# Transformer layer: rotary attention, two layer norms, block-rounded SiLU-gated feed-forward

A Trainium2 kernel in raw Bass, and a series of changes to it. Each change is traced through the code, then its result is given.

The kernel transposes the feed-forward weights, then projects q, k and v in 16 chunks, applies the rotary tables and splits q and k into three bf16 parts. Attention follows over 64 heads: PE forms score tiles in a ring of four PSUM banks, vector takes row maxima, scalar applies Exp, and PE accumulates the value product in bank 7. The tail runs 64 token tiles of 128 rows through projection, first norm, block rounding, gate and up, SiLU, rounding, down projection and second norm. In each `run_steps` loop, step s runs every stage `(lag, fn)` on tile s - lag, in the order of the list. Every engine has its own instruction stream, and only the semaphore counts written by hand order one engine against another.

## The inputs

The reference program's inputs, by name, type and shape:

~~~text
L0_attn_x: float32 [4, 2048, 256]
L0_attn_sin: float32 [1369, 16]
L0_attn_cos: float32 [1369, 16]
L0_attn_w_qkv: float32 [256, 768]
L0_attn_b_qkv: float32 [768]
L0_attn_w_proj: float32 [256, 256]
L0_attn_b_proj: float32 [256]
L0_ffn_w_gate: float32 [704, 256]
L0_ffn_w_up: float32 [704, 256]
L0_ffn_w_down: float32 [256, 704]
~~~

## The kernel

This version passes the check below. Parts that the changes do not touch are left out, as marked.

~~~python
from contextlib import ExitStack
import concourse.bass as bass
from concourse import mybir
F32 = mybir.dt.float32
BF16 = mybir.dt.bfloat16
I32 = mybir.dt.int32
ALU = mybir.AluOpType
ACT = mybir.ActivationFunctionType
AX = mybir.AxisListType
P = 128
B, N, C = 4, 2048, 256
H, DH = 16, 16
HALF = DH // 2
G = B * H
ROPE = 1369
PRE = N - ROPE
FF = 704
FH = FF // 2
BLK = 16
CT = C // P
CHUNK = 512
CHUNKS = N // CHUNK
NCH = B * CHUNKS
KT = N // P
TILES = B * KT
SCALE = 0.25
EPS = 1e-5
PARTS = 3
STACK = 6 * DH
ROWS = STACK + PARTS
UNROLL = 4
FK = [(0, 128), (128, 128), (256, FH - 256)]
BELOW = 1.0 + 2.0 ** -22
ROUND = 1.5 * 2.0 ** 22
EXPONENT = 0x7F800000
TILES_S = KT * CHUNKS
S_BANKS, T_BANKS, O_BANK = 4, 3, 7
AHEAD = 4
RING = []
for _i in range(TILES_S):
    RING.append(("s", _i, 0))
    if _i == AHEAD - 1:
        RING.append(("m", CHUNKS - 1, -1))
    elif _i % 16 == AHEAD - 1:
        RING.append(("m", _i // 16 - 1, 0))
VAR_STEPS = 6
LN_STEPS = 6
class Turn:
    def __init__(self, eng, i):
        self.eng, self.i, self.products = eng, i, {}
    def __mul__(self, k):
        if k not in self.products:
            self.products[k] = self.eng.snap(self.i * k)
        return self.products[k]
class At:
    def __init__(self, i, c):
        self.i, self.c, self.u = i, c, c % UNROLL
    def times(self, k, plus=0):
        return self.i * (UNROLL * k) + (self.c * k + plus)
    def back(self, steps):
        return At(self.i, self.c - steps)
    def static(self, c):
        return isinstance(self.i, int) and self.c == c
    def quad(self, k, plus=0):
        return self.i * k + (self.c // UNROLL * k + plus)
def wait_after(eng, sem, value):
    if not isinstance(value, int) or value > 0:
        eng.wait_ge(sem, value)
def run_steps(eng, total, stages):
    longest = max(lag for lag, _ in stages)
    first = -(-(longest + UNROLL) // UNROLL) * UNROLL
    last = total // UNROLL * UNROLL
    def straight(s):
        for lag, fn in stages:
            if 0 <= s - lag < total:
                fn(At(0, s - lag))
    if last - first < UNROLL:
        first = last = total + longest
    for s in range(first):
        straight(s)
    if last > first:
        with eng.Fori(0, (last - first) // UNROLL) as register:
            i = Turn(eng, register)
            for u in range(UNROLL):
                for lag, fn in stages:
                    fn(At(i, first + u - lag))
        for s in range(last, total + longest):
            straight(s)
def ring_place(kind, i):
    return next(q for q, (k, j, _) in enumerate(RING) if (k, j) == (kind, i))
def t_bank(i):
    return S_BANKS + (i % T_BANKS if i < TILES_S - 1 else 1)
def before_in_bank(i):
    d = 1
    while t_bank((i - d) % TILES_S) != t_bank(i):
        d += 1
    return d
def each_head(eng, first, fn):
    turns = (G - first) // UNROLL
    for g in range(first):
        fn(At(0, g))
    with eng.Fori(0, turns) as register:
        i = Turn(eng, register)
        for j in range(UNROLL):
            fn(At(i, first + j))
    for g in range(first + turns * UNROLL, G):
        fn(At(0, g))
def layer_kernel(nc, x, xT, sinT, cosT, w_qk, w_v, b_qk, b_v, w_proj, b_proj, w_gate, w_up, w_down, eye, out):
    nc.disable_value_cache = True
    ctx = ExitStack()
    with ctx:
        def sb(name, shape, dt=F32):
            return ctx.enter_context(nc.sbuf_tensor(name, shape, dt))
        def sem(name):
            return ctx.enter_context(nc.semaphore(name))
        qk_dram = nc.dram_tensor("qk_parts", (B, 4, PARTS, 2, 8, HALF, N), BF16, kind="Internal").ap()
        qk_heads = qk_dram.rearrange("b (m k) j s h d t -> (b m) k j s h d t", k=2)
        att_dram = nc.dram_tensor("att", (G, DH + 1, N), F32, kind="Internal").ap()
        inv_dram = nc.dram_tensor("inverse_sums", (G, N), F32, kind="Internal").ap()
        ps = ctx.enter_context(nc.psum_tensor("ps", [P, 8, 512], F32))
# ... lines 121 to 132 left out
        def carve():
            at = [0]
            def take(words, pattern=None, dt=F32, **dims):
                a = arena[:, at[0]:at[0] + words]
                at[0] += words
                assert at[0] <= arena_words
                if dt != F32:
                    a = a.bitcast(dt)
                return a.rearrange(pattern, **dims) if pattern else a
            return take
# ... lines 143 to 154 left out
        WB = (6 * C + 6 * C + 2 * FF) // BLK
# ... lines 156 to 219 left out
        LEFT = FF - 5 * P
        block = ctx.enter_context(nc.Block())
        @block.sync
        def _(sp):
# ... lines 224 to 226 left out
            sp.dma_start(wd_n, w_down.rearrange("(r p) f -> p r f", p=P)).then_inc(wffn_in, 16)
            sp.dma_start(ident[:, :], eye).then_inc(ident_in, 16)
            sp.dma_start(wqk, w_qk.rearrange("(c p) n -> p c n", p=P)).then_inc(wa_in, 16)
            sp.dma_start(wv, w_v.rearrange("(c p) n -> p c n", p=P)).then_inc(wa_in, 16)
# ... lines 231 to 239 left out
            def load_x(n):
                wait_after(sp, v_psum, n.times(2, -2))
                sp.dma_start(xt[n.u % 2], xT.rearrange("(c p) t -> p c t", p=P)[:, :, bass.ds(n.times(CHUNK), CHUNK)]
                             ).then_inc(xt_in[n.u % 2], 16)
            def store_parts(n):
                sp.wait_ge(parts_ready, n.times(1, 1))
                for j in range(PARTS):
                    dst = qk_dram[n.quad(1)].rearrange("m j s h d t -> j (s h d) m t")
                    sp.dma_start(dst[j, :, :, n.u * CHUNK:(n.u + 1) * CHUNK], part[n.u % 2][:, j]
                                 ).then_inc(parts_out[n.u % 2], 16)
            run_steps(sp, NCH, [(0, load_x), (3, store_parts)])
            for p in range(2):
                sp.wait_ge(parts_out[p], 16 * PARTS * NCH // 2)
            def load_stack(bm, h8):
                slot = h8 % 4
                for i, j in enumerate((0, 0, 0, 1, 1, 2)):
                    sp.dma_start(qs[slot][DH * i:DH * i + DH, :], qk_heads[bm, 0, j, :, h8]).then_inc(slot_in[slot], 16)
                for i, n in ((0, 3), (3, 2), (5, 1)):
                    sp.dma_start(ks[slot][DH * i:DH * i + DH * n, :], qk_heads[bm, 1, 0:n, :, h8]
                                 ).then_inc(slot_in[slot], 16)
            def head(bm, c):
                g = bm * 8 + c if isinstance(bm, int) else G // 2
                g1, g2, g3, bm4 = (k if isinstance(bm, int) else sp.snap(k) for k in (
                    bm * 8 + (c - 1), bm * 8 + (c - 2), bm * 8 + (c - 3), bm + (c + 4) // 8))
                if 1 <= g <= G:
                    sp.wait_ge(o_out, bm * 8 + c)
                    for qb in range(CHUNKS):
                        sp.dma_start(att_dram[g1, :, qb * CHUNK:(qb + 1) * CHUNK],
                                     ost[(c - 1) % 2][32 * qb:32 * qb + DH + 1, :]).then_inc(o_store[(c - 1) % 2], 16)
                if 2 <= g <= G + 1:
                    if g >= 6:
                        sp.wait_ge(inv_out[(c - 2) % 4], bm * 32 + 16 * ((c - 6) // 4 + 1))
                    sp.wait_ge(o_store[c % 2], bm * (64 * CHUNKS) + 16 * CHUNKS * ((c - 2) // 2 + 2))
                    sp.dma_start(sum_t[(c - 2) % 4], att_dram[g2, DH, :].rearrange("(p t) -> p t", p=P)
                                 ).then_inc(sum_in[(c - 2) % 4], 16)
                if g >= 3:
                    sp.wait_ge(inverted, bm * 8 + (c - 2))
                    sp.dma_start(inv_dram[g3].rearrange("(p t) -> p t", p=P), sum_t[(c - 3) % 4]
                                 ).then_inc(inv_out[(c - 3) % 4], 16)
                if g < G - 4:
                    sp.wait_ge(t_psum, bm * (8 * TILES_S) + (c + 1) * TILES_S)
                    load_stack(bm4, (c + 4) % 8)
            for h8 in range(4):
                load_stack(0, h8)
            for c in range(8):
                head(0, c)
            with sp.Fori(1, G // 8 - 1) as bm:
                for c in range(8):
                    head(bm, c)
            for c in range(8):
                head(G // 8 - 1, c)
            att_v = att_dram.rearrange("(b g) r t -> b g r t", b=B)
            inv_v = inv_dram.rearrange("(b g) t -> b g t", b=B)
            def load_tile(b, q, c):
                if not isinstance(q, int):
                    sp.wait_ge(y_done, b * KT + q * 4 + (c - 3))
                for ct in range(CT):
                    heads, tokens = slice(ct * 8, ct * 8 + 8), bass.ds(q * (4 * P) + c * P, P)
                    sp.dma_start(at_r[c][:, ct], att_v[b, heads, 0:DH, tokens]).then_inc(c_in[c], 16)
                    sp.dma_start(sm_r[c][:, ct], inv_v[b, heads, tokens].unsqueeze(1).broadcast_to([8, DH, P])
                                 ).then_inc(c_in[c], 16)
                sp.dma_start(xr_r[c], x[bass.ds(b * N + q * (4 * P) + c * P, P), :]).then_inc(c_in[c], 16)
# ... lines 302 to 317 left out
        def _(pe):
# ... lines 319 to 321 left out
            for nat in (wg_n, wu_n):
                for ct in range(CT):
                    for r0, nr in ((0, 4), (4, 2)):
                        wait_after(pe, wt_out, n - 3)
                        for r in range(r0, r0 + nr):
                            rows = min(P, FF - r * P)
                            mm = nc.tensor.transpose(ps[:, n % 4, (r - r0) * P:(r - r0) * P + rows],
                                                     nat[0:rows, r, ct * P:ct * P + P], ident[0:rows, 0:rows])
                        mm.then_inc(wt_psum, 1)
                        n += 1
            for hf in range(2):
                for r in range(CT):
                    wait_after(pe, wt_out, n - 3)
                    for j, (f0, nf) in enumerate(FK):
                        mm = nc.tensor.transpose(ps[0:nf, n % 4, j * P:j * P + P],
                                                 wd_n[:, r, hf * FH + f0:hf * FH + f0 + nf], ident[:, :])
                    mm.then_inc(wt_psum, 1)
                    n += 1
            pe.wait_ge(wt_out, 12)
            pe.wait_ge(wa_in, 64)
            def project(n):
                p = n.u % 2
                pe.wait_ge(xt_in[p], n.quad(32, 16 * (n.u // 2 + 1)))
                for m in range(4):
                    wait_after(pe, qk_out, n.times(4, m - 3))
                    for c in range(CT):
                        mm = nc.tensor.matmul(ps[:, m, :], wqk[:, c, m * P:(m + 1) * P], xt[p][:, c],
                                              start=(c == 0), stop=(c == CT - 1))
                    mm.then_inc(qk_psum, 1)
                for v in range(2):
                    wait_after(pe, v_out, n.times(2, v - 1))
                    for t in range(2):
                        for c in range(CT):
                            mm = nc.tensor.matmul(ps[:, 4 + v, t * C:(t + 1) * C],
                                                  xt[p][:, c, (2 * v + t) * P:(2 * v + t + 1) * P], wv[:, c],
                                                  start=(c == 0), stop=(c == CT - 1))
                    mm.then_inc(v_psum, 1)
            run_steps(pe, NCH, [(0, project)])
            pe.wait_ge(b_const, 2)
            pe.wait_ge(prep, 5)
            pe.wait_ge(qk_out, 4 * NCH)
            pe.wait_ge(v_out, 2 * NCH)
            def ring_free(g, q):
                back = q - S_BANKS
                if g.static(0) and back >= 0 and RING[back][2] < 0:
                    back -= S_BANKS
                if g.static(G):
                    back -= S_BANKS
                if g.static(0) and back < 0:
                    return
                kind, i, head_off = RING[back]
                h = g.back((1 if back < 0 else 0) - head_off)
                if kind == "s":
                    pe.wait_ge(s_done, h.times(TILES_S, i + 1))
                else:
                    pe.wait_ge(mt_out, h.times(CHUNKS, i + 1))
            def s_tile(g, i):
                if i == 0:
                    pe.wait_ge(slot_in[g.u], g.quad(144, 144))
                q = ring_place("s", i)
                ring_free(g, q)
                qt, kc = i // CHUNKS, i % CHUNKS
                nc.tensor.matmul(ps[:, q % S_BANKS, :], qs[g.u][0:STACK, qt * P:(qt + 1) * P],
                                 ks[g.u][0:STACK, kc * CHUNK:(kc + 1) * CHUNK],
                                 start=True, stop=True).then_inc(s_psum, 1)
            def m_tile(g, r):
                pe.wait_ge(m_split, g.times(CHUNKS, r + 1))
                q = ring_place("m", r)
                ring_free(g.back(RING[q][2]), q)
                bank = ps[96:99, q % S_BANKS, :].bitcast(BF16)
                for t in range(4):
                    mm = nc.tensor.transpose(bank[:, t * P:(t + 1) * P], mp[g.u % 2][:, 4 * r + t, 0:PARTS], ident16[:, :])
                mm.then_inc(mt_psum, 1)
            def t_tile(g, kb, qb):
                i = kb * CHUNKS + qb
                if kb == 0:
                    pe.wait_ge(mt_out, g.times(CHUNKS, qb + 1))
                wait_after(pe, p_ready, g.times(TILES_S, i - before_in_bank(i) + 1))
                nc.tensor.matmul(ps[:, t_bank(i), :], ks[g.u][0:ROWS, kb * P:(kb + 1) * P],
                                 qs[g.u][0:ROWS, qb * CHUNK:(qb + 1) * CHUNK],
                                 start=True, stop=True).then_inc(t_psum, 1)
            def pv(g, kb):
                if kb == 0:
                    pe.wait_ge(v_staged, g.times(1, 1))
                    wait_after(pe, o_out, g.times(1))
                pe.wait_ge(p_ready, g.times(TILES_S, CHUNKS * (kb + 1)))
                for qb in range(CHUNKS):
                    mm = nc.tensor.matmul(ps[32 * qb:32 * qb + 32, O_BANK, :], vs[g.u % 2][:, kb, :],
                                          pt[kb % 2][:, qb * CHUNK:(qb + 1) * CHUNK],
                                          start=(kb == 0), stop=(kb == KT - 1))
                mm.then_inc(pv_step, 1)
            def head(g):
                nxt, after = g.back(-1), g.back(-2)
                for kb in range(KT):
                    for qb in range(CHUNKS):
                        t_tile(g, kb, qb)
                        i = kb * CHUNKS + qb + AHEAD
                        if i < TILES_S and not g.static(G - 1):
                            s_tile(nxt, i)
                        elif i >= TILES_S and not g.static(G - 1) and not g.static(G - 2):
                            s_tile(after, i - TILES_S)
                    if kb % 4 == 3 and not g.static(G - 1):
                        m_tile(nxt, kb // 4)
                    if kb:
                        pv(g, kb - 1)
                    elif not g.static(0):
                        pv(g.back(1), KT - 1)
            for kind, i, head_off in RING:
                if kind == "s":
                    s_tile(At(0, 0), i)
                elif not head_off:
                    m_tile(At(0, 0), i)
            for i in range(AHEAD):
                s_tile(At(0, 1), i)
            m_tile(At(0, 0), CHUNKS - 1)
            each_head(pe, 1, head)
            pv(At(0, G - 1), KT - 1)
            pe.wait_ge(wp_in, 32)
            pe.wait_ge(o_out, G)
            pe.wait_ge(s_done, G * TILES_S)
            def proj(n):
                pe.wait_ge(att_n, n.times(1, 1))
                wait_after(pe, y_done, n.times(1))
                for ct in range(CT):
                    mm = nc.tensor.matmul(ps[:, 0, 0:C], at_r[n.u][:, ct], wp[:, ct], start=(ct == 0), stop=(ct == CT - 1))
                mm.then_inc(proj_psum, 1)
            def xT_tile(n):
                pe.wait_ge(xh_done, n.times(1, 1))
                wait_after(pe, hT_out, n.times(2, -4))
                for ct in range(CT):
                    mm = nc.tensor.transpose(ps[:, 1, ct * P:(ct + 1) * P], xh_r[n.u][:, ct * P:(ct + 1) * P], ident[:, :])
                mm.then_inc(xhT_psum, 1)
            def gate_up(n):
                pe.wait_ge(xhT_out, n.times(1, 1))
                for hf in range(2):
                    wait_after(pe, h_done, n.times(2, hf - 1))
                    for ct in range(CT):
                        for w, bank in ((wgT, 2 + 2 * hf), (wuT, 3 + 2 * hf)):
                            mm = nc.tensor.matmul(ps[:, bank, 0:FH], xhT_r[n.u % 2][:, ct], w[:, ct, hf * FH:(hf + 1) * FH],
                                                  start=(ct == 0), stop=(ct == CT - 1))
                    mm.then_inc(gu_psum, 1)
            def hT_tile(n):
                for hf, bank in enumerate((6, 1)):
                    pe.wait_ge(hq_done, n.times(2, hf + 1))
                    wait_after(pe, hT_out, n.times(2, hf - 1))
                    if hf and not (isinstance(n.i, int) and n.c + 2 >= TILES):
                        pe.wait_ge(xhT_out, n.times(1, 3))
                    for j, (f0, nf) in enumerate(FK):
                        mm = nc.tensor.transpose(ps[0:nf, bank, j * P:(j + 1) * P],
                                                 hh_r[n.u][:, hf * FH + f0:hf * FH + f0 + nf], ident[:, :])
                    mm.then_inc(hT_psum, 1)
            def down(n):
                wait_after(pe, y2_done, n.times(1))
                pe.wait_ge(hT_out, n.times(2, 2))
                for k in range(6):
                    nf = FK[k % 3][1]
                    mm = nc.tensor.matmul(ps[:, 7, 0:C], hT_r[n.u % 2][0:nf, k], wdT[0:nf, k],
                                          start=(k == 0), stop=(k == 5))
                mm.then_inc(dn_psum, 1)
            run_steps(pe, TILES, [(7, xT_tile), (2, proj), (9, hT_tile), (7, gate_up), (9, down)])
        @block.scalar
        def _(act):
            n = 0
            for wT in (wgT, wuT):
                for ct in range(CT):
                    for c0, c1 in ((0, 4 * P), (4 * P, FF)):
                        act.wait_ge(wt_psum, n + 1)
                        nc.scalar.activation(wT[:, ct, c0:c1], ps[:, n % 4, 0:c1 - c0], ACT.Copy).then_inc(wt_out, 1)
                        n += 1
            for hf in range(2):
                for r in range(CT):
                    act.wait_ge(wt_psum, n + 1)
                    nc.scalar.activation(wdT[:, 3 * hf:3 * hf + 2, r * P:(r + 1) * P],
                                         ps[:, n % 4, 0:2 * P].rearrange("p (j t) -> p j t", j=2), ACT.Copy)
                    nf = FK[2][1]
                    nc.scalar.activation(wdT[0:nf, 3 * hf + 2, r * P:(r + 1) * P], ps[0:nf, n % 4, 2 * P:3 * P],
                                         ACT.Copy).then_inc(wt_out, 1)
                    n += 1
            act.wait_ge(wa_in, 64)
            act.wait_ge(prep, 4)
            act.wait_ge(wt_out, 12)
            def qk_out_of_psum(n):
                p = n.u % 2
                wait_after(act, t1_done, n.times(1, -1))
                for m in range(4):
                    act.wait_ge(qk_psum, n.times(4, m + 1))
                    nc.scalar.activation(q_f[p][:, m], ps[:, m, :], ACT.Identity, bias=bqk[:, m:m + 1],
                                         scale=1.0 if m % 2 else SCALE).then_inc(qk_out, 1)
                act.wait_ge(qk_out, n.times(4, 4))
                wait_after(act, qr_done, n.times(1, -1))
                for a, b in ((0, 64), (64, 0)):
                    nc.scalar.activation(rot[p][a:a + 64], q_f[p][b:b + 64], ACT.Copy).then_inc(rot_ready, 1)
            run_steps(act, NCH, [(0, qk_out_of_psum)])
            act.sem_inc(o_store[0], 16 * CHUNKS)
            act.sem_inc(o_store[1], 16 * CHUNKS)
            def maxima(g, r):
                bank = ring_place("m", r) % S_BANKS
                act.wait_ge(mt_psum, g.times(CHUNKS, r + 1))
                nc.scalar.activation(qs[g.u][96:99, r * CHUNK:(r + 1) * CHUNK],
                                     ps[96:99, bank, :].bitcast(BF16)[:, 0:CHUNK], ACT.Copy).then_inc(mt_out, 1)
            def out_of_psum(g):
                act.wait_ge(pv_step, g.times(KT, KT))
                act.wait_ge(o_store[g.u % 2], g.quad(32 * CHUNKS, 16 * CHUNKS * (g.u // 2 + 1)))
                nc.scalar.activation(ost[g.u % 2], ps[:, O_BANK, :], ACT.Copy).then_inc(o_out, 1)
            def head(g):
                for kb in range(KT):
                    wait_after(act, pv_step, g.times(KT, kb - 1))
                    for qb in range(CHUNKS):
                        i = kb * CHUNKS + qb
                        act.wait_ge(t_psum, g.times(TILES_S, i + 1))
                        nc.scalar.activation(pt[kb % 2][:, qb * CHUNK:(qb + 1) * CHUNK],
                                             ps[:, t_bank(i), :], ACT.Exp).then_inc(p_ready, 1)
                        if not g.static(0) and kb == 1 and qb == 0:
                            out_of_psum(g.back(1))
                    if kb % 4 == 3 and not g.static(G - 1):
                        maxima(g.back(-1), kb // 4)
            for r in range(CHUNKS):
                maxima(At(0, 0), r)
            each_head(act, 1, head)
            out_of_psum(At(0, G - 1))
            def norm1(n):
                act.wait_ge(ln1_step, n.quad(LN_STEPS, LN_STEPS))
                wait_after(act, y2_done, n.times(1, -3))
                nc.scalar.activation(x1_r[n.u], y_r[n.u], ACT.Identity, bias=shift1[:, n.u:n.u + 1],
                                     scale=rstd1[:, n.u:n.u + 1]).then_inc(x1_done, 1)
            def norm2(n):
                act.wait_ge(ln2_step, n.quad(LN_STEPS, LN_STEPS))
                wait_after(act, out_st[n.u], n.quad(16))
                nc.scalar.activation(o_r[n.u], y2_r[n.u], ACT.Identity, bias=shift2[:, n.u:n.u + 1],
                                     scale=rstd2[:, n.u:n.u + 1]).then_inc(o_done, 1)
            def store_out(n):
                act.wait_ge(o_done, n.times(1, 1))
                act.dma_start(out[bass.ds(n.times(P), P), :], o_r[n.u]).then_inc(out_st[n.u], 16)
            def xT_out(n):
                act.wait_ge(xhT_psum, n.times(1, 1))
                wait_after(act, gu_psum, n.times(2, -2))
                nc.scalar.activation(xhT_r[n.u % 2], ps[:, 1, 0:C].rearrange("p (c t) -> p c t", c=CT),
                                     ACT.Copy).then_inc(xhT_out, 1)
            def hT_out_of_psum(n):
                wait_after(act, dn_psum, n.times(1, -1))
                for hf, bank in enumerate((6, 1)):
                    act.wait_ge(hT_psum, n.times(2, hf + 1))
                    nf = FK[2][1]
                    nc.scalar.activation(hT_r[n.u % 2][:, 3 * hf:3 * hf + 2], ps[:, bank, 0:2 * P]
                                         .rearrange("p (k t) -> p k t", k=2), ACT.Copy)
                    nc.scalar.activation(hT_r[n.u % 2][0:nf, 3 * hf + 2], ps[0:nf, bank, 2 * P:3 * P],
                                         ACT.Copy).then_inc(hT_out, 1)
            def silu(n):
                wait_after(act, h_done, n.times(2, -2))
                for hf in range(2):
                    act.wait_ge(gu_psum, n.times(2, hf + 1))
                    nc.scalar.activation(e_r[n.u % 2][:, hf * FH:(hf + 1) * FH], ps[:, 2 + 2 * hf, 0:FH], ACT.Silu
                                         ).then_inc(e_done, 1)
            def std(n, step, var, sd, done):
                if n.u == 3:
                    act.wait_ge(step, n.quad(VAR_STEPS, VAR_STEPS))
                    nc.scalar.activation(sd, var, ACT.Sqrt).then_inc(done, 1)
            run_steps(act, TILES, [
                (14, norm2), (6, norm1), (7, xT_out), (9, hT_out_of_psum), (7, silu),
                (2, lambda n: std(n, var1_step, var1, std1, std1_done)),
                (10, lambda n: std(n, var2_step, var2, std2, std2_done)), (14, store_out)])
            for c in range(4):
                act.wait_ge(out_st[c], 16 * TILES // 4)
        @block.vector
        def _(dve):
            def quantise(jobs):
                def v(a):
                    return a.rearrange("p (b e) -> p b e", e=BLK)
                def bc(a, blocks):
                    return a.unsqueeze(2).broadcast_to([P, blocks, BLK])
                for k in range(1, 9):
                    for x, xn, m, am, sc, inv, step, at, blocks in jobs:
                        if k > 1:
                            dve.wait_ge(step, at({3: 1, 4: 2}.get(k, k - 1)))
                        if k == 1:
                            ins = nc.vector.tensor_reduce(am, v(x), AX.X, ALU.max, apply_absolute_value=True)
                        elif k == 2:
                            ins = nc.vector.tensor_scalar(inv, am, BELOW / 6.0, 1e-12 * BELOW, ALU.mult, ALU.max)
                        elif k == 3:
                            ins = nc.vector.tensor_scalar(sc, am, 1.0 / 6.0, 1e-12, ALU.mult, ALU.max)
                        elif k == 4:
                            ins = nc.vector.reciprocal(inv, inv)
                        elif k == 5:
                            ins = nc.vector.tensor_tensor(v(xn), v(x), bc(inv, blocks), ALU.mult)
                        elif k == 6:
                            ins = nc.vector.tensor_scalar(m.bitcast(I32), xn.bitcast(I32), EXPONENT, None, ALU.bitwise_and)
                        elif k == 7:
                            ins = nc.vector.tensor_scalar(m, m, 1.0, ROUND, ALU.max, ALU.mult)
                        else:
                            ins = nc.vector.tensor_tensor(xn, xn, m, ALU.add)
                        ins.then_inc(step, 1)
# ... lines 613 to 622 left out
            dve.wait_ge(tab_in, 64)
            nc.vector.tensor_scalar(sin_t[0:64, PRE:N], sin_t[0:64, PRE:N], -1.0, None, ALU.mult).then_inc(prep, 1)
            dve.wait_ge(wa_in, 64)
            nc.vector.tensor_scalar(bqk[:, 0:4:2], bqk[:, 0:4:2], SCALE, None, ALU.mult).then_inc(prep, 1)
            dve.wait_ge(ident_in, 16)
            nc.vector.tensor_copy(ident16[:, :], ident[:, :]).then_inc(prep, 1)
            dve.wait_ge(prep, 5)
            def times_cos(n):
                p = n.u % 2
                dve.wait_ge(qk_out, n.times(4, 4))
                wait_after(dve, parts_ready, n.times(1, -1))
                nc.vector.tensor_tensor(rop[p], q_f[p], cos_t[:, n.u * CHUNK:(n.u + 1) * CHUNK].unsqueeze(1)
                                        .broadcast_to([P, 4, CHUNK]), ALU.mult).then_inc(t1_done, 1)
            def rope_and_first_part(n):
                p = n.u % 2
                dve.wait_ge(rotsin, n.times(1, 1))
                dve.wait_ge(t1_done, n.times(1, 1))
                nc.vector.tensor_tensor(rop[p], rop[p], rot[p], ALU.add).then_inc(qr_done, 1)
                dve.wait_ge(qr_done, n.times(1, 1))
                wait_after(dve, parts_out[p], n.quad(32 * PARTS, 16 * PARTS * (n.u // 2)))
                nc.vector.tensor_copy(part[p][:, 0], rop[p]).then_inc(p1_done, 1)
            def other_parts(n):
                p = n.u % 2
                dve.wait_ge(r1_done, n.times(1, 1))
                nc.vector.tensor_copy(part[p][:, 1], rop[p]).then_inc(p2_done, 1)
                dve.wait_ge(p2_done, n.times(1, 1))
                nc.vector.tensor_tensor(part[p][:, 2], rop[p], part[p][:, 1], ALU.subtract).then_inc(parts_ready, 1)
            def v_out_of_psum(n):
                for v in range(2):
                    dve.wait_ge(v_psum, n.times(2, v + 1))
                    k0 = n.u * 4 + 2 * v
                    base = n.quad(H * KT * DH)
                    dst = v_all[:, bass.ds(base, H * KT * DH)].rearrange("p (h t d) -> p t h d", h=H, t=KT)
                    nc.vector.tensor_tensor(dst[:, k0:k0 + 2], ps[:, 4 + v, :].rearrange("p (t h d) -> p t h d", t=2, h=H),
                                            bv_bc.rearrange("p (h d) -> p h d", h=H).unsqueeze(1)
                                            .broadcast_to([P, 2, H, DH]), ALU.add).then_inc(v_out, 1)
            run_steps(dve, NCH, [(2, other_parts), (0, times_cos), (0, v_out_of_psum), (1, rope_and_first_part)])
            def maxima(g):
                for i in range(TILES_S):
                    qt, kc = i // CHUNKS, i % CHUNKS
                    dve.wait_ge(s_psum, g.times(TILES_S, i + 1))
                    nc.vector.tensor_reduce(mx[g.u % 2][:, qt, kc:kc + 1], ps[:, ring_place("s", i) % S_BANKS, :], AX.X,
                                            ALU.max).then_inc(s_done, 1)
                    if i % 16 == 15:
                        dve.wait_ge(s_done, g.times(TILES_S, i + 1))
                        r = i // 16
                        nc.vector.tensor_reduce(nm[g.u % 2][:, 4 * r:4 * r + 4], mx[g.u % 2][:, 4 * r:4 * r + 4], AX.X,
                                                ALU.max, negate=True).then_inc(neg_max, 1)
                    if i == 47 and not (isinstance(g.i, int) and g.c < 3):
                        invert_sums(g.back(3))
            def invert_sums(g):
                dve.wait_ge(sum_in[g.u], g.quad(16, 16))
                nc.vector.reciprocal(sum_t[g.u], sum_t[g.u]).then_inc(inverted, 1)
# ... lines 676 to 680 left out
            def variance(n, bn, sums, var, in_bn, step):
                if n.u != 3:
                    return
                at = lambda k: n.quad(VAR_STEPS, k)
                dve.wait_ge(in_bn, n.times(1, 1))
# ... lines 686 to 694 left out
            def inverse_std(n, sums, var, sd, r, shift, done, step, used):
                if n.u != 3:
                    return
                at = lambda k: n.quad(LN_STEPS, k)
                def link(k, ins):
                    ins.then_inc(step, 1)
                    dve.wait_ge(step, at(k))
                dve.wait_ge(done, n.quad(1, 1))
                wait_after(dve, used, n.times(1, -3))
                link(1, nc.vector.reciprocal(sd, sd))
                link(2, nc.vector.tensor_tensor(ln_t, sd, sd, ALU.mult))
                link(3, nc.vector.tensor_tensor(ln_t, ln_t, var, ALU.mult))
                link(4, nc.vector.tensor_scalar(ln_t, ln_t, -0.5, 1.5, ALU.mult, ALU.add))
                link(5, nc.vector.tensor_tensor(r, sd, ln_t, ALU.mult))
                nc.vector.scalar_tensor_tensor(out=shift, in0=sums, scalar=-0.5, in1=r,
                                               op0=ALU.mult, op1=ALU.mult).then_inc(step, 1)
            def residual1(n):
                dve.wait_ge(proj_psum, n.times(1, 1))
                dve.wait_ge(xb_done, n.times(1, 1))
                wait_after(dve, x1_done, n.times(1, -3))
                nc.vector.tensor_tensor(y_r[n.u], ps[:, 0, 0:C], xr_r[n.u], ALU.add).then_inc(y_done, 1)
                dve.wait_ge(y_done, n.times(1, 1))
                nc.vector.bn_stats(bn1[:, n.u], y_r[n.u]).then_inc(y_step, 1)
                variance(n, bn1, sum1, var1, y_step, var1_step)
            def residual2(n):
                dve.wait_ge(dn_psum, n.times(1, 1))
                wait_after(dve, o_done, n.times(1, -3))
                nc.vector.tensor_tensor(y2_r[n.u], ps[:, 7, 0:C], x1_r[n.u], ALU.add).then_inc(y2_done, 1)
                dve.wait_ge(y2_done, n.times(1, 1))
                nc.vector.bn_stats(bn2[:, n.u], y2_r[n.u]).then_inc(y2_step, 1)
                variance(n, bn2, sum2, var2, y2_step, var2_step)
            def job_x(n):
                p = n.u % 2
                dve.wait_ge(x1_done, n.times(1, 1))
                wait_after(dve, xhT_psum, n.times(1, -3))
                wait_after(dve, xh_done, n.times(1, -1))
                return (x1_r[n.u], xh_r[n.u], xm_r[p], x_am[p], x_sc[p], x_inv[p], xq_step, lambda k: n.times(8, k), C // BLK)
            def job_h(n):
                p = n.u % 2
                wait_after(dve, hq_done, n.times(2, -2))
                dve.wait_ge(h_done, n.times(2, 2))
                return (hh_r[n.u], hh_r[n.u], hm_r[p], h_am[p], h_sc[p], h_inv[p], hq_step, lambda k: n.times(8, k), FF // BLK)
            def quantise_xh(n):
                quantise([job_x(n)] + ([job_h(n.back(2))] if n.c >= 2 else []))
            def quantise_last_h(n):
                if n.static(TILES - 2) or n.static(TILES - 1):
                    quantise([job_h(n)])
            def silu_up(n):
                wait_after(dve, hT_psum, n.times(2, -6))
                for hf in range(2):
                    cols = slice(hf * FH, (hf + 1) * FH)
                    dve.wait_ge(e_done, n.times(2, hf + 1))
                    nc.vector.tensor_tensor(hh_r[n.u][:, cols], ps[:, 3 + 2 * hf, 0:FH], e_r[n.u % 2][:, cols],
                                            ALU.mult).then_inc(h_done, 1)
            run_steps(dve, TILES, [
                (3, lambda n: inverse_std(n, sum1, var1, std1, rstd1, shift1, std1_done, ln1_step, x1_done)),
                (11, lambda n: inverse_std(n, sum2, var2, std2, rstd2, shift2, std2_done, ln2_step, o_done)),
                (10, residual2), (2, residual1), (6, quantise_xh), (8, quantise_last_h), (7, silu_up)])
        @block.gpsimd
        def _(pool):
            nc.gpsimd.memset(wg_n[LEFT:P, 5, :], 0.0)
            nc.gpsimd.memset(wu_n[LEFT:P, 5, :], 0.0).then_inc(w_pad, 1)
            pool.wait_ge(prep, 4)
            def times_sin(n):
                p = n.u % 2
                pool.wait_ge(rot_ready, n.times(2, 2))
                nc.gpsimd.tensor_tensor(rot[p], rot[p], sin_t[:, n.u * CHUNK:(n.u + 1) * CHUNK].unsqueeze(1)
                                        .broadcast_to([P, 4, CHUNK]), ALU.mult).then_inc(rotsin, 1)
            def less_first_part(n):
                p = n.u % 2
                pool.wait_ge(p1_done, n.times(1, 1))
                nc.gpsimd.tensor_tensor(rop[p], rop[p], part[p][:, 0], ALU.subtract).then_inc(r1_done, 1)
            run_steps(pool, NCH, [(0, times_sin), (1, less_first_part)])
            pool.wait_ge(parts_ready, NCH)
            for p in range(2):
                pool.wait_ge(parts_out[p], 16 * PARTS * NCH // 2)
            for s in range(4):
                mm = nc.gpsimd.memset(ks[s][96:99, :], 1.0)
            mm.then_inc(b_const, 1)
            pool.wait_ge(b_const, 1)
            nc.gpsimd.memset(ones[:, :], 1.0)
            for p in range(2):
                nc.gpsimd.memset(vs[p][:, :, DH + 1:], 0.0)
                mm = nc.gpsimd.memset(vs[p][:, :, DH:DH + 1], 1.0)
            mm.then_inc(b_const, 1)
            pool.wait_ge(v_out, 2 * NCH)
            pool.wait_ge(b_const, 2)
            def stage_v(g):
                nc.gpsimd.tensor_copy(vs[g.u % 2][:, :, 0:DH], v_all[:, bass.ds(g.times(KT * DH), KT * DH)]
                                      .rearrange("p (t d) -> p t d", t=KT)).then_inc(v_staged, 1)
# ... lines 785 to 801 left out
            def normalise(n):
                pool.wait_ge(c_in[n.u], n.quad(80, 80))
                nc.gpsimd.tensor_tensor(at_r[n.u], at_r[n.u], sm_r[n.u], ALU.mult).then_inc(att_n, 1)
                nc.gpsimd.tensor_tensor(xr_r[n.u], xr_r[n.u], bp_bc[:, :], ALU.add).then_inc(xb_done, 1)
            def rounded(t, m, sc, step, at, done, blocks):
                v = t.rearrange("p (b e) -> p b e", e=BLK)
                nc.gpsimd.tensor_tensor(t, t, m, ALU.subtract).then_inc(step, 1)
                pool.wait_ge(step, at)
                nc.gpsimd.tensor_tensor(v, v, sc.unsqueeze(2).broadcast_to([P, blocks, BLK]), ALU.mult).then_inc(done, 1)
            def round_x(n):
                pool.wait_ge(xq_step, n.times(8, 8))
                rounded(xh_r[n.u], xm_r[n.u % 2], x_sc[n.u % 2], xr_step, n.times(1, 1), xh_done, C // BLK)
            def round_h(n):
                p, nb = n.u % 2, FH // BLK
                for hf in range(2):
                    cols = slice(hf * FH, (hf + 1) * FH)
                    pool.wait_ge(hq_step, n.times(8, 8))
                    rounded(hh_r[n.u][:, cols], hm_r[p][:, cols], h_sc[p][:, hf * nb:(hf + 1) * nb], hr_step,
                            n.times(2, hf + 1), hq_done, nb)
            run_steps(pool, TILES, [(1, normalise), (6, round_x), (8, round_h)])
def kernel(**inputs):
# ... lines 823 to 827 left out
    def halves_first(t):
        rows = t.shape[0]
        return t.reshape(rows, 2, 2, 8, 2, HALF).transpose(0, 2, 1, 4, 3, 5).reshape(rows, 2 * C)
# ... lines 831 to 848 left out
    args = [nc.dram_tensor(f"in_{k}", v.shape, mybir.dt.from_np(v.dtype), kind="ExternalInput").ap()
            for k, v in arrays.items()]
    out = nc.dram_tensor("out", (B * N, C), F32, kind="ExternalOutput").ap()
# ... lines 852 to 855 left out
~~~

## The check

Each version is built for the chip and then run in the instruction-level simulator with its race detector on. The run must end, and the outputs must be finite and agree with the reference within bounds. A version can fail by a data race (a PSUM bank conflict among them), a semaphore race, a deadlock, NaN or inf, wrong values, a read of memory that it has not written, or a refusal by the build. The simulator fills memory that was never written with NaN and refuses most reads of bytes that still belong to an earlier tile.

## Change 1, to the kernel above

~~~diff
--- before.py
+++ after.py
@@ -259,8 +259,9 @@
                                  ).then_inc(slot_in[slot], 16)
             def head(bm, c):
                 g = bm * 8 + c if isinstance(bm, int) else G // 2
-                g1, g2, g3, bm4 = (k if isinstance(bm, int) else sp.snap(k) for k in (
-                    bm * 8 + (c - 1), bm * 8 + (c - 2), bm * 8 + (c - 3), bm + (c + 4) // 8))
+                g1, g2, g3, bm4, left = (k if isinstance(bm, int) else sp.snap(k) for k in (
+                    bm * 8 + (c - 1), bm * 8 + (c - 2), bm * 8 + (c - 3), bm + (c + 4) // 8,
+                    bm * 32 + 16 * ((c - 6) // 4 + 1)))
                 if 1 <= g <= G:
                     sp.wait_ge(o_out, bm * 8 + c)
                     for qb in range(CHUNKS):
@@ -364,8 +365,6 @@
             def ring_free(g, q):
                 back = q - S_BANKS
                 if g.static(0) and back >= 0 and RING[back][2] < 0:
-                    back -= S_BANKS
-                if g.static(G):
                     back -= S_BANKS
                 if g.static(0) and back < 0:
                     return
~~~

The change adds a snapped value, left, to head on the sync engine and drops the g.static(G) step back from ring_free. Two things are to be checked: whether the value that ring_free waits for on s_done or mt_out is reached when m_tile passes it head G, and whether the extra sp.snap leaves g1, g2, g3 and bm4 as they were.

The ring entry `("m", CHUNKS - 1, -1)` stands at place 4, behind score tiles 0 to 3. G and TILES_S are both 64, and `each_head` runs heads 61 to 63 with static indices. In `head` for 62, at kb = 15, `m_tile(nxt, kb // 4)` is head 63 with r = 3, so `ring_free` receives head 64. Now `back` is 4 - 4 = 0, `RING[0]` is `("s", 0, 0)`, and `h.times(TILES_S, i + 1)` gives 64·64 + 1 = 4097 on `s_done`.

`left` is a fifth member of the tuple. The four older names keep their expressions and order, and no line reads `left`, so that place holds.

Score tiles exist for heads 0 to 63 only, because `not g.static(G - 2)` skips head 64. That is 4096 tiles, and each `s_done` follows one, so PE stands one short for good. Its transposes would bring `mt_psum` to 63·4 + 4. Scalar waits for that in `maxima` of head 63, so `out_of_psum` of head 62 is never issued, and sync waits for its `o_out`. The kernel deadlocks.

Verdict: it deadlocks.

Result: the version deadlocked.

~~~text
DeadlockException: Deadlock detected!
simulate(): machine quiescent with 33 timeline(s) still parked — deadlock:
  core 0 I-11870: parked on SemWait { wait: SyncWait { sync_type: semaphore, id: 156, ant_name: Some("mt_psum"), wait_mode: sem_ge_imm, wait_value: Some(256), wait_reg: None }, receive_overhead_ns: 8 }
  core 0 I-11872: parked on DeviceAcquire { device: Engine { engine: Activation, component: WAIT_STAGE }, role: OTHER, parts: DeviceParts { mask: 65535, mode: 0 } }
  core 0 I-15515: parked on SemWait { wait: SyncWait { sync_type: semaphore, id: 112, ant_name: Some("sum_in1"), wait_mode: sem_ge_imm, wait_value: Some(256), wait_reg: None }, receive_overhead_ns: 7 }
  core 0 I-15517: parked on DeviceAcquire { device: Engine { engine: DVE, component: WAIT_STAGE }, role: OTHER, parts: DeviceParts { mask: 65535, mode: 0 } }
[cut]
~~~

## Change 2, to the kernel above

~~~diff
--- before.py
+++ after.py
@@ -577,9 +577,9 @@
                     act.wait_ge(step, n.quad(VAR_STEPS, VAR_STEPS))
                     nc.scalar.activation(sd, var, ACT.Sqrt).then_inc(done, 1)
             run_steps(act, TILES, [
-                (14, norm2), (6, norm1), (7, xT_out), (9, hT_out_of_psum), (7, silu),
+                (14, norm2), (6, norm1), (7, xT_out), (14, store_out), (9, hT_out_of_psum),
                 (2, lambda n: std(n, var1_step, var1, std1, std1_done)),
-                (10, lambda n: std(n, var2_step, var2, std2, std2_done)), (14, store_out)])
+                (10, lambda n: std(n, var2_step, var2, std2, std2_done)), (7, silu)])
             for c in range(4):
                 act.wait_ge(out_st[c], 16 * TILES // 4)
         @block.vector
~~~

The change reorders the scalar engine's last run_steps list, so that store_out comes before hT_out_of_psum and silu comes last. Two things are to be checked: whether store_out still follows the norm2 that fills its o_r slot, and whether every wait ahead of silu in a step can be met without the e_done that silu then raises.

`norm2` stands first and `store_out` fourth, both at lag 14. The store's `act.wait_ge(o_done, n.times(1, 1))` is met by the `norm2` of the same tile, three entries earlier in the step. The slot returns at tile n+4, whose `norm2` waits for `out_st[n.u]` at `n.quad(16)`, so the store has finished with it.

Only `silu_up` waits on `e_done`, and it is the last entry of the vector list. In step s the vector entries before it serve scalar's waits: `inverse_std` serves both norms, and `residual1` and `residual2` serve the two `std`. `norm1` needs `y2_done` ≥ s-9 from `residual2` of s-10, which needs `o_done` ≥ s-13 from this step's `norm2` and `down` of step s-1.

`xT_out` needs `xT_tile` of s-7, fed by `quantise_xh` of step s-1. `hT_out_of_psum` needs `hT_tile` of s-9, whose `xhT_out` ≥ s-6 comes from the `xT_out` just issued and whose `hq_done` goes back to `silu` two steps earlier. None of these waits needs the `e_done` that `silu` of s-7 raises.

Verdict: it passes the check.

Result: the version passed the check.

## Change 3, to the kernel above

~~~diff
--- before.py
+++ after.py
@@ -555,7 +555,7 @@
             def xT_out(n):
                 act.wait_ge(xhT_psum, n.times(1, 1))
                 wait_after(act, gu_psum, n.times(2, -2))
-                nc.scalar.activation(xhT_r[n.u % 2], ps[:, 1, 0:C].rearrange("p (c t) -> p c t", c=CT),
+                nc.scalar.activation(xhT_r[n.u % 2], ps[:, 0, C:2 * C].rearrange("p (c t) -> p c t", c=CT),
                                      ACT.Copy).then_inc(xhT_out, 1)
             def hT_out_of_psum(n):
                 wait_after(act, dn_psum, n.times(1, -1))
~~~

The change makes xT_out copy columns C:2*C of PSUM bank 0 into xhT_r, in place of columns 0:C of bank 1. Two things are to be checked: whether the columns read hold the transposes that xT_tile makes of xh_r, and whether the read is ordered against the writes of proj to bank 0.

`xT_tile` writes `ps[:, 1, ct * P:(ct + 1) * P]`, bank 1, columns 0 to 255. In bank 0 the tail writes only `ps[:, 0, 0:C]`, from `proj`. Columns 256 to 511 of bank 0 still hold attention scores, so the copy gets no transpose of `xh_r`.

PE's list puts `(7, xT_tile)` ahead of `(2, proj)`. Step 7 issues `xT_tile` for tile 0 and then `proj` for tile 5, which waits only for `att_n` ≥ 6 and `y_done` ≥ 5. `xT_out` for tile 0 waits for `xhT_psum` ≥ 1, which covers PE through `xT_tile` but not the two matmuls behind it. Its `gu_psum` value is -2, so no wait is emitted. Nothing orders the read of bank 0 against those matmuls.

Separate columns do not help. The Trainium skill, page "PSUM — Partial Sum Buffer", states that two engines on one bank and quadrant collide even at disjoint columns. The stale columns would show only in the outputs, compared after the kernel ends, so the race is met first.

Verdict: it fails with a data race.

Result: the version failed with a data race.

~~~text
PsumBankConflict: PSUM bank conflict (core 0): Activation READ(ps) and the earlier PE WRITE(ps) both use PSUM bank 0, partitions 0-31, and nothing orders them: the earlier instruction is PE instruction #13618 and engine Activation is only synchronized with PE instructions through #13616. Two engines may not access one 2048-byte PSUM bank within the same 32-partition quadrant at the same time, reads included and whether or not their bytes overlap (here partitions 0-127 on PE and 0-127 on Activation): the bank is one single-ported RAM per partition and the hardware does not arbitrate. On trn2 the NEFF runs to completion and NRT reports TRAINIUM_NC_ERROR_TYPE_PSUM_COLLISION (NRT_EXEC_COMPLETED_WITH_ERR, code 1004), a colliding read can return corrupted data and a colliding Activation or DVE write is mostly dropped; measured for every pairing of a PE write, an Activation read or write and a DVE read or write in one block, clean across quadrants and across banks. Order the two with a semaphore wait, or put them on different banks. (neuron-cc's scheduler fences such pairs, in a pass concourse does not run; Tile serializes the accesses to each PSUM bank.)
[cut]
~~~

## Change 4, to the kernel above

~~~diff
--- before.py
+++ after.py
@@ -740,7 +740,7 @@
                 if n.static(TILES - 2) or n.static(TILES - 1):
                     quantise([job_h(n)])
             def silu_up(n):
-                wait_after(dve, hT_psum, n.times(2, -6))
+                wait_after(dve, xhT_psum, n.times(1, -1))
                 for hf in range(2):
                     cols = slice(hf * FH, (hf + 1) * FH)
                     dve.wait_ge(e_done, n.times(2, hf + 1))
~~~

The change makes silu_up wait for xhT_psum to reach n-1, in place of hT_psum at 2n-6. Two things are to be checked: whether hT_tile has finished reading hh_r[n.u] for the tile four back before silu_up overwrites it, and whether xhT_psum can reach that value without anything silu_up has yet to produce.

`hh_r` is indexed by `n.u`, four slots, so `silu_up` for tile n overwrites what `hT_tile` for n-4 reads in PE step n+5. The new wait takes `xhT_psum` ≥ n-1 from `xT_tile` for n-2, also in step n+5, and PE's list puts `xT_tile` ahead of `hT_tile`. That wait alone leaves the read uncovered. Each write, though, also follows `dve.wait_ge(e_done, n.times(2, hf + 1))`. `silu` for n waits for `gu_psum` ≥ 2n+1, raised by `gate_up` for n in step n+7, two steps behind that `hT_tile`. The Trainium skill, page "TensorE: Matmul & The Clock Gate", states that matmuls complete in program order and that a transpose is one. The slot has been read.

`silu_up` for n stands in vector step n+7. `xT_tile` for n-2 needs `xh_done` ≥ n-1, fed by `quantise_xh` in vector step n+4, and `hT_out` ≥ 2n-8, tiles up to n-5. Ahead of it on PE, `gate_up` for n-3 needs `h_done` up to 2n-6, raised by `silu_up` for n-4. Every producer precedes `silu_up` for n, so no circle forms.

Verdict: it passes the check.

Result: the version passed the check.

## Change 5, on top of change 2

~~~diff
--- before.py
+++ after.py
@@ -30,6 +30,7 @@
 ROWS = STACK + PARTS
 UNROLL = 4
 FK = [(0, 128), (128, 128), (256, FH - 256)]
+FULL, LESS = (0, 1, 3, 4), (2, 5)
 BELOW = 1.0 + 2.0 ** -22
 ROUND = 1.5 * 2.0 ** 22
 EXPONENT = 0x7F800000
@@ -445,12 +446,33 @@
                 for ct in range(CT):
                     mm = nc.tensor.matmul(ps[:, 0, 0:C], at_r[n.u][:, ct], wp[:, ct], start=(ct == 0), stop=(ct == CT - 1))
                 mm.then_inc(proj_psum, 1)
-            def xT_tile(n):
-                pe.wait_ge(xh_done, n.times(1, 1))
-                wait_after(pe, hT_out, n.times(2, -4))
-                for ct in range(CT):
-                    mm = nc.tensor.transpose(ps[:, 1, ct * P:(ct + 1) * P], xh_r[n.u][:, ct * P:(ct + 1) * P], ident[:, :])
+            def h_transpose(n, k, bank, j):
+                nf = FK[k % 3][1]
+                f0 = k // 3 * FH + FK[k % 3][0]
+                return nc.tensor.transpose(ps[0:nf, bank, j * P:(j + 1) * P], hh_r[n.u][:, f0:f0 + nf], ident[:, :])
+            def transpose(x_n, h_n, n):
+                if h_n:
+                    pe.wait_ge(hq_done, h_n.times(2, 2))
+                    wait_after(pe, hT_out, h_n.times(1))
+                    for j, k in enumerate(FULL):
+                        mm = h_transpose(h_n, k, 6, j)
+                    mm.then_inc(hT_psum, 1)
+                if x_n:
+                    pe.wait_ge(xh_done, x_n.times(1, 1))
+                wait_after(pe, xhT_out, n.times(1) if x_n else TILES)
+                if h_n:
+                    for j, k in enumerate(LESS):
+                        mm = h_transpose(h_n, k, 1, j)
+                if x_n:
+                    for ct in range(CT):
+                        mm = nc.tensor.transpose(ps[:, 1, C + ct * P:C + (ct + 1) * P],
+                                                 xh_r[x_n.u][:, ct * P:(ct + 1) * P], ident[:, :])
                 mm.then_inc(xhT_psum, 1)
+            def transpose_xh(n):
+                transpose(n, n.back(2) if n.c >= 2 else None, n)
+            def transpose_last_h(n):
+                if n.static(TILES - 2) or n.static(TILES - 1):
+                    transpose(None, n, n.back(-2))
             def gate_up(n):
                 pe.wait_ge(xhT_out, n.times(1, 1))
                 for hf in range(2):
@@ -460,25 +482,15 @@
                             mm = nc.tensor.matmul(ps[:, bank, 0:FH], xhT_r[n.u % 2][:, ct], w[:, ct, hf * FH:(hf + 1) * FH],
                                                   start=(ct == 0), stop=(ct == CT - 1))
                     mm.then_inc(gu_psum, 1)
-            def hT_tile(n):
-                for hf, bank in enumerate((6, 1)):
-                    pe.wait_ge(hq_done, n.times(2, hf + 1))
-                    wait_after(pe, hT_out, n.times(2, hf - 1))
-                    if hf and not (isinstance(n.i, int) and n.c + 2 >= TILES):
-                        pe.wait_ge(xhT_out, n.times(1, 3))
-                    for j, (f0, nf) in enumerate(FK):
-                        mm = nc.tensor.transpose(ps[0:nf, bank, j * P:(j + 1) * P],
-                                                 hh_r[n.u][:, hf * FH + f0:hf * FH + f0 + nf], ident[:, :])
-                    mm.then_inc(hT_psum, 1)
             def down(n):
                 wait_after(pe, y2_done, n.times(1))
-                pe.wait_ge(hT_out, n.times(2, 2))
-                for k in range(6):
+                pe.wait_ge(hT_out, n.times(1, 1))
+                for j, k in enumerate(FULL + LESS):
                     nf = FK[k % 3][1]
-                    mm = nc.tensor.matmul(ps[:, 7, 0:C], hT_r[n.u % 2][0:nf, k], wdT[0:nf, k],
-                                          start=(k == 0), stop=(k == 5))
+                    mm = nc.tensor.matmul(ps[:, 7, 0:C], hT_r[n.u % 2][0:nf, j], wdT[0:nf, k],
+                                          start=(j == 0), stop=(j == 5))
                 mm.then_inc(dn_psum, 1)
-            run_steps(pe, TILES, [(7, xT_tile), (2, proj), (9, hT_tile), (7, gate_up), (9, down)])
+            run_steps(pe, TILES, [(2, proj), (7, transpose_xh), (9, transpose_last_h), (7, gate_up), (9, down)])
         @block.scalar
         def _(act):
             n = 0
@@ -559,13 +571,12 @@
                                      ACT.Copy).then_inc(xhT_out, 1)
             def hT_out_of_psum(n):
                 wait_after(act, dn_psum, n.times(1, -1))
-                for hf, bank in enumerate((6, 1)):
-                    act.wait_ge(hT_psum, n.times(2, hf + 1))
-                    nf = FK[2][1]
-                    nc.scalar.activation(hT_r[n.u % 2][:, 3 * hf:3 * hf + 2], ps[:, bank, 0:2 * P]
-                                         .rearrange("p (k t) -> p k t", k=2), ACT.Copy)
-                    nc.scalar.activation(hT_r[n.u % 2][0:nf, 3 * hf + 2], ps[0:nf, bank, 2 * P:3 * P],
-                                         ACT.Copy).then_inc(hT_out, 1)
+                act.wait_ge(hT_psum, n.times(1, 1))
+                nc.scalar.activation(hT_r[n.u % 2][:, 0:4], ps[:, 6, :].rearrange("p (k t) -> p k t", k=4), ACT.Copy)
+                act.wait_ge(xhT_psum, n.times(1, 3))
+                nf = FK[2][1]
+                nc.scalar.activation(hT_r[n.u % 2][0:nf, 4:6], ps[0:nf, 1, 0:2 * P].rearrange("p (k t) -> p k t", k=2),
+                                     ACT.Copy).then_inc(hT_out, 1)
             def silu(n):
                 wait_after(act, h_done, n.times(2, -2))
                 for hf in range(2):
@@ -656,7 +667,7 @@
                     nc.vector.tensor_tensor(dst[:, k0:k0 + 2], ps[:, 4 + v, :].rearrange("p (t h d) -> p t h d", t=2, h=H),
                                             bv_bc.rearrange("p (h d) -> p h d", h=H).unsqueeze(1)
                                             .broadcast_to([P, 2, H, DH]), ALU.add).then_inc(v_out, 1)
-            run_steps(dve, NCH, [(2, other_parts), (0, times_cos), (0, v_out_of_psum), (1, rope_and_first_part)])
+            run_steps(dve, NCH, [(1, rope_and_first_part), (2, other_parts), (0, times_cos), (0, v_out_of_psum)])
             def maxima(g):
                 for i in range(TILES_S):
                     qt, kc = i // CHUNKS, i % CHUNKS
@@ -740,7 +751,7 @@
                 if n.static(TILES - 2) or n.static(TILES - 1):
                     quantise([job_h(n)])
             def silu_up(n):
-                wait_after(dve, hT_psum, n.times(2, -6))
+                wait_after(dve, xhT_psum, n.times(1, -1))
                 for hf in range(2):
                     cols = slice(hf * FH, (hf + 1) * FH)
                     dve.wait_ge(e_done, n.times(2, hf + 1))
~~~

The change merges xT_tile and hT_tile into transpose, regroups the six hh_r blocks over banks 6 and 1, and adjusts semaphore counts and vector order. Two things are to be checked: whether the waits on hT_psum, hT_out and xhT_psum match their increments through the last two tiles, and whether xT_out reads the bank 1 columns that transpose fills from xh_r.

`transpose` raises `hT_psum` once per hidden tile and `xhT_psum` once per call. `transpose_xh` runs for tiles 0 to 63 and carries hidden tile n-2 from n = 2 on; `transpose_last_h` adds hidden tiles 62 and 63. That makes 62 + 2 = 64 on `hT_psum` and 66 on `xhT_psum`. `hT_out_of_psum` waits for `n.times(1, 1)` and `n.times(1, 3)`, which are 64 and 66 at tile 63. It raises `hT_out` once per tile, as `down` expects. The last two calls wait for `xhT_out` at TILES, the 64 that `xT_out` raises. The counts hold.

In bank 1 the `LESS` blocks go to `j * P`, columns 0 to 255, on partitions 0 to 95. `xh_r` goes to `C + ct * P`, columns 256 to 511. `xT_out` is unchanged from the version it starts from and reads `ps[:, 1, 0:C]`.

From tile 2 on, `xhT_r` thus receives hidden blocks 2 and 5 of tile n-2, with old scores on partitions 96 to 127. Tiles 0 and 1 receive old scores only. `gate_up` multiplies these in place of `xh_r`, and the output is wrong.

Verdict: it gives wrong values.

Result: the version gave wrong values.

~~~text
output 0 (4, 2048, 256): relative error 3.998e-02 (under 2e-2 is asked for); farthest at (0, 93, 51): -0.15324226021766663 for -0.9354888796806335
~~~
